# A change to a kernel

A Trainium2 kernel in raw Bass. Each change is traced through the code before it is run; then its result is given, and at the end why.

## The inputs

From the reference program:

~~~python
kernel_name = 'mk_xattn_ffn_d4_seqx_r4_f731e7'
~~~

The reference program's inputs, by name, type and shape:

~~~text
x: float32 [2, 1024, 256]
ctx_1024: float32 [2, 64, 256]
itok_BxS_8_8191: int32 [2, 1024]
itok_BxS2_1_8191: int32 [2, 64]
mask_BxSxS2_if1: int32 [2, 1024, 64]
L0_xattn_w_cq: float32 [256]
L0_xattn_b_cq: float32 []
L0_xattn_w_c: float32 [256]
L0_xattn_b_c: float32 []
L0_xattn_w_q: float32 [256]
L0_xattn_b_q: float32 []
L0_xattn_W_l: float32 [256, 1024]
L0_xattn_b_l: float32 [256]
L0_ffn_wqkv: float32 [2, 256, 1536]
L0_ffn_q_scale: float32 [2, 64]
L0_ffn_k_scale: float32 [2, 64]
L0_ffn_wo: float32 [2, 512, 256]
L0_ffn_ln_g: float32 [2, 256]
L0_ffn_ln_b: float32 [2, 256]
L0_ffn_w1: float32 [2, 256, 1364]
L0_ffn_b1: float32 [2, 1364]
L0_ffn_w2: float32 [2, 682, 256]
L0_ffn_b2: float32 [2, 256]
L1_ffn_w_router: float32 [8, 256]
L1_ffn_w_gate: float32 [512, 256]
L1_ffn_w_down: float32 [8, 256, 512]
L2_xattn_w_q: float32 [256, 256]
L2_xattn_b_q: float32 [256]
L2_xattn_w_k: float32 [256, 256]
L2_xattn_b_k: float32 [256]
L2_xattn_w_v: float32 [256, 256]
L2_xattn_b_v: float32 [256]
L2_xattn_w_o: float32 [256, 256]
L2_xattn_b_o: float32 [256]
L2_ffn_clip_x: float32 [1]
L2_ffn_clip_down: float32 [1]
L2_ffn_w_gate: float32 [704, 256]
L2_ffn_w_up: float32 [704, 256]
L2_ffn_w_down: float32 [256, 704]
L3_xattn_W_q: float32 [256, 256]
L3_xattn_W_k: float32 [256, 256]
L3_xattn_W_v: float32 [256, 256]
L3_xattn_W_o: float32 [256, 256]
L3_ffn_gate_w: float32 [256, 8]
L3_ffn_w1: float32 [8, 256, 512]
L3_ffn_w2: float32 [8, 512, 256]
~~~

## The kernel

This version passes the check below. Parts that the changes do not touch are left out, as marked.

~~~python
from contextlib import ExitStack
import numpy as np
import concourse.bass as bass
from concourse import mybir
ALU = mybir.AluOpType
ACT = mybir.ActivationFunctionType
AX = mybir.AxisListType
F32 = mybir.dt.float32
BF16 = mybir.dt.bfloat16
I32 = mybir.dt.int32
U32 = mybir.dt.uint32
P = 128
BATCH, SEQ, D = 2, 1024, 256
CTX = 64
DCH = D // P
TILES = SEQ // P
ALL_TILES = BATCH * TILES
EPS = 1e-5
MASKED = -1e30
# ... lines 20 to 22 left out
        self.sem, self.base, self.per = sem, LIFT, 0
# ... lines 24 to 26 left out
    def at(self, turn, k=1):
        return turn * self.per + (self.base + k)
    def before(self, turn, k=1):
# ... lines 30 to 32 left out
class Chain:
    def __init__(self, sem):
        self.sem = sem
    def begin(self, engine):
        self.engine, self.n = engine, 0
        engine.sem_clear(self.sem)
    def link(self, instruction):
        self.n += 1
        instruction.then_inc(self.sem, 1)
        self.engine.wait_ge(self.sem, self.n)
def memory(e, ctx, stage):
    return lambda name, shape, dt=F32: ctx.enter_context(e.nc.sbuf_tensor(f"{stage}_{name}", shape, dt))
def flat(ap):
    return ap.rearrange("p a b -> p (a b)")
def tile_of(buf, it, b):
    return flat(buf[:, bass.ds(it + b * TILES, 1), :])
# ... lines 49 to 57 left out
        self.scores_psum = new("scores_psum")
        self.max_ready = new("max_ready")
        self.probs_ready = new("probs_ready")
        self.probsT_psum = new("probsT_psum")
# ... lines 62 to 74 left out
        self.hT_ready = new("hT_ready")
        self.sq_ready = new("sq_ready")
        self.v_ready = new("v_ready")
# ... lines 78 to 84 left out
        self.mixed_psum = new("mixed_psum")
# ... lines 86 to 91 left out
        self.h2_ready = new("h2_ready")
        self.h2T_psum = new("h2T_psum")
        self.h2T_ready = new("h2T_ready")
# ... lines 95 to 97 left out
        self.bias_ready = new("bias_ready")
        self.pT_act = new("pT_act")
        self.pT_dve = new("pT_dve")
        self.hid_psum = new("hid_psum")
        self.gate_ready = new("gate_ready")
        self.ff_ready = new("ff_ready")
# ... lines 104 to 125 left out
        self.qk_psum = new("qk_psum")
# ... lines 127 to 131 left out
        self.scaled = new("scaled")
# ... lines 133 to 136 left out
def build(nc, dram, out):
    with ExitStack() as ctx:
        def sem(name):
            return ctx.enter_context(nc.semaphore(name))
        e = Env(nc, dram, out)
        sb = lambda name, shape, dt=F32: ctx.enter_context(nc.sbuf_tensor(name, shape, dt))
        e.psum = ctx.enter_context(nc.psum_tensor("banks", [P, 8, 512], F32))
        e.ps = [e.psum[:, i, :] for i in range(8)]
# ... lines 145 to 147 left out
        e.ident = sb("ident", [P, P])
        e.ident_bf = sb("ident_bf", [P, P], BF16)
# ... lines 150 to 208 left out
GROUP = ALL_TILES // GROUPS
def group_stats_dve(e, v, g):
    s, dve, own = e.s, e.chain["dve"], slice(g * GROUP, (g + 1) * GROUP)
# ... lines 212 to 219 left out
def group_stats_pool(e, p, g):
    s, own = e.s, slice(g * GROUP, (g + 1) * GROUP)
# ... lines 222 to 232 left out
    for ch in range(DCH):
        mm = pe.transpose(e.ps[bank][:, ch * P:(ch + 1) * P], e.cs[:, b, ch * P:(ch + 1) * P], e.ident[:])
# ... lines 235 to 255 left out
def pipeline(engine, order, turns, width, item, first, step, cuts=None, wait=None, depth=3):
# ... lines 257 to 275 left out
def turns_of_tiles(engine, order, first, step, depth=3):
    pipeline(engine, order, TILES, 1, lambda it, n: it, first, step, depth=depth)
def tiles(engine, order, first, step, depth=3):
    pipeline(engine, order, TILES, BATCH, Tile, first, step, depth=depth)
# ... lines 280 to 288 left out
        sb = memory(e, ctx, "l0_ffn_in")
# ... lines 290 to 296 left out
        self.mask32 = sb("mask32", [P, 3, 2 * P])
# ... lines 298 to 301 left out
        sb = memory(e, ctx, "l0_xattn_in")
# ... lines 303 to 344 left out
def l0_xattn(e, given, ffn):
    nc, s, d, ps = e.nc, e.s, e.dram, e.ps
    with ExitStack() as ctx:
        sb = memory(e, ctx, "l0_xattn")
# ... lines 349 to 361 left out
        top = sb("top", [P, BATCH])
# ... lines 363 to 394 left out
        both = (s.c_kept, s.cT_kept, s.c_ready, s.cT_psum, s.cT_ready, s.scores_psum, s.max_ready, s.probsT_psum, s.probsT_ready,
                s.mix_ready, s.out_psum, s.x_done)
# ... lines 397 to 399 left out
        C_BANK, SCORES, MIX, MIX_T, OUT, PROBS_T = 0, 1, 2, 4, 6, 7
        pair_of = lambda buf, it: buf.rearrange("p (b t) n -> p b t n", b=BATCH)[:, :, bass.ds(it, 1), :].rearrange("p b t n -> p b (t n)")
        with nc.Block() as block:
            @block.tensor
            def _(pe):
# ... lines 405 to 421 left out
                def probs_transposed(it):
                    pe.wait_ge(s.probs_ready.sem, s.probs_ready.at(it, 2))
                    pe.wait_ge(s.probsT_ready.sem, s.probsT_ready.before(it))
                    pe.transpose(ps[PROBS_T][:, 0:P], flat(a[:]), e.ident[:]).then_inc(s.probsT_psum.sem, 1)
# ... lines 426 to 440 left out
                def project(it):
                    pe.wait_ge(s.x_done.sem, s.x_done.before(it))
                    for b in range(BATCH):
                        pe.wait_ge(s.mixT_ready.sem, s.mixT_ready.at(it, b + 1))
                        own = slice(b * D, (b + 1) * D)
# ... lines 446 to 470 left out
            def _(act_):
# ... lines 472 to 476 left out
                def exp(it):
                    act_.wait_ge(s.max_ready.sem, s.max_ready.at(it))
                    act_.wait_ge(s.probsT_psum.sem, s.probsT_psum.before(it))
                    for b in range(BATCH):
                        nc.scalar.activation(a[:, b, :], ps[SCORES][:, b * CTX:(b + 1) * CTX], ACT.Exp,
                                             bias=nmax[:, bass.ds(it + b * TILES, 1)],
                                             accum_out=a_sum[:, bass.ds(it + b * TILES, 1)]).then_inc(s.probs_ready.sem, 1)
# ... lines 484 to 509 left out
            def _(v):
# ... lines 511 to 518 left out
                def maxima(it):
                    v.wait_ge(s.scores_psum.sem, s.scores_psum.at(it))
                    v.tensor_reduce(nmax[:].rearrange("p (b t) -> p b t", b=BATCH)[:, :, bass.ds(it, 1)],
                                    ps[SCORES][:, 0:BATCH * CTX].rearrange("p (b n) -> p b n", b=BATCH), AX.X, ALU.max, negate=True)\
                     .then_inc(s.max_ready.sem, 1)
                def mixed(it):
# ... lines 525 to 566 left out
        with nc.Block() as block:
# ... lines 568 to 583 left out
            def _(act_):
                act_.wait_ge(s.max_ready.sem, s.max_ready.at(0, 2))
                for b in range(BATCH):
                    ex = nc.scalar.activation(b_att[:, b * TILES:(b + 1) * TILES], nmax[:, b * TILES:(b + 1) * TILES], ACT.Exp,
                                              bias=ngtop[:, b:b + 1], scale=-1.0, accum_out=b_att_sum[:, b:b + 1])
                ex.then_inc(s.probs_ready.sem, 1)
            @block.tensor
            def _(pe):
# ... lines 592 to 594 left out
                for b in range(BATCH):
                    for ch in range(DCH):
                        for t in range(TILES):
                            k = b * TILES + t
                            mm = pe.matmul(ps[1][:, b * DCH + ch:b * DCH + ch + 1], c_all[:, k, ch * P:(ch + 1) * P],
                                           b_att[:, k:k + 1], start=(b, ch, t) == (0, 0, 0), stop=t == TILES - 1,
                                           skip_group_check=True)
# ... lines 602 to 606 left out
        with nc.Block() as block:
            @block.scalar
            def _(act_):
                with act_.Fori(0, TILES) as it:
                    for b in range(BATCH):
                        act_.wait_ge(s.out_psum.sem, s.out_psum.before(it, b + 1))
                        nc.scalar.copy(flat(e.cT[:, b, :, :]), tile_of(cT_all, it, b)).then_inc(s.cT_ready.sem, 1)
# ... lines 614 to 635 left out
HEADS, DH = 8, 64
INNER = HEADS * DH
HID = int(D * 4 * 2 / 3)
FCH = -(-HID // P)
FPAIRS = FCH // 2
FW = [min(P, HID - j * P) for j in range(FCH)]
LAYERS = 2
HALF = TILES // 2
def slot_of(head):
    return head // 4 * 4 + head % 2 * 2 + head // 2 % 2
def in_slots(ap):
# ... lines 647 to 652 stand in the diff
    with ExitStack() as ctx:
        sb = memory(e, ctx, "l0_ffn")
        wqkv, wo, w2, all_cols, all_b2, qk_scale, shift, mask32 = (ffn.wqkv, ffn.wo, ffn.w2, ffn.all_cols, ffn.all_b2, ffn.qk_scale, ffn.shift, ffn.mask32)
        y = sb("y", [P, ALL_TILES, D])
        w1 = sb("w1", [P, DCH, 2 * HID])
# ... lines 658 to 665 stand in the diff
        hT = sb("hT", [P, BATCH, 2, DCH, P + 1])
        work = sb("work", [P, BATCH, HEADS, 2 * P])
        pT = sb("pT", [P, BATCH, 2 * HEADS, P])
        ss = sb("ss", [P, BATCH, 2 * HEADS])
        rn = sb("rn", [P, BATCH, 2 * HEADS])
# ... lines 671 to 677 stand in the diff
        rden = sb("att_rden", [P, BATCH, HEADS])
        rden_wide = sb("rden_wide", [P, INNER])
# ... lines 680 to 692 left out
        with nc.Block() as block:
# ... lines 694 to 698 left out
            def _(p):
                p.memset(kT[:], 0.0)
                p.memset(vv[:], 0.0)
            @block.vector
            def _(v):
# ... lines 704 to 710 stand in the diff
        four = (s.ys_ready, s.yT_psum, s.hT_ready, s.qk_psum, s.v_psum, s.sq_ready, s.v_ready, s.ss_ready, s.norm_ready, s.q_norm_ready,
                s.rot_ready, s.qkT_psum, s.qT_ready, s.kT_ready, s.rden_ready, s.rden_wide, s.mixed_psum, s.mix_ready, s.mixT_psum,
                s.mixT_ready, s.out_psum, s.y1_ready, s.shift_psum, s.shift_var, s.shift_rstd, s.h2_ready, s.h2T_psum,
                s.h2T_ready, s.y1b_ready, s.ffn_out, s.y_done)
# ... lines 715 to 718 left out
        begin(4 * FPAIRS, s.hid_psum, s.gate_ready, s.ff_ready)
        class Item:
            def __init__(self, layer, i, q, opens=False, closes=False):
                self.opens, self.closes, self.q = opens and q < BATCH, closes, q
# ... lines 723 to 732 stand in the diff
                def item(at):
                    if at < 4:
                        return Item(layer, i, at, closes=closes)
                    return following and Item(*following, at - 4, crossing, closes or crossing)
# ... lines 737 to 759 left out
        with nc.Block() as block:
# ... lines 761 to 770 left out
            def _(p):
# ... lines 772 to 777 left out
                def norms(m):
                    p.wait_ge(s.ss_ready.sem, s.ss_ready.at(m.turn, m.k))
                    p.wait_ge(s.rot_ready.sem, s.rot_ready.at(m.turn, m.k - 2))
                    p.tensor_tensor(rn[:, m.b, HEADS:], ss[:, m.b, HEADS:], e.neg_half[:, 0:HEADS], ALU.pow).then_inc(s.norm_ready.sem, 1)
                def q_norms(m):
                    p.wait_ge(s.bias_ready.sem, s.bias_ready.at(m.turn, 4 * (m.k - 2)))
                    p.tensor_tensor(rn[:, m.b, 0:HEADS], ss[:, m.b, 0:HEADS], e.neg_half[:, 0:HEADS], ALU.pow)\
                     .then_inc(s.q_norm_ready.sem, 1)
                def widened(m):
                    p.wait_ge(s.rden_ready.sem, s.rden_ready.at(m.turn, m.k))
                    p.wait_ge(s.mixT_psum.sem, s.mixT_psum.at(m.turn, m.k - 1))
                    p.tensor_tensor(rden_wide[:].rearrange("p (h x) -> p h x", x=DH), rden[:, m.b, :].unsqueeze(2).broadcast_to((P, HEADS, DH)),
                                    e.ones[:, 0:1].unsqueeze(2).broadcast_to((P, HEADS, DH)), ALU.mult).then_inc(s.rden_wide.sem, 1)
# ... lines 791 to 802 left out
                def step(old, now, new, after):
# ... lines 804 to 815 left out
                    if old and old.closes and old.q == 3:
                        rstd_of(old.i, 3)
                layers(p, pool, lambda layer: None, first, step)
            @block.tensor
# ... lines 820 to 839 stand in the diff
                        mm.then_inc((s.qk_psum if n == 1 else s.v_psum).sem, 1)
                def qk_transposed(m):
                    pe.wait_ge(s.rot_ready.sem, s.rot_ready.at(m.turn, m.k))
                    for n, bank in enumerate((Q_T, K_T)):
                        for j in range(4):
                            mm = pe.transpose(ps[:, bank, j * P:(j + 1) * P],
# ... lines 846 to 881 stand in the diff
                                h = 2 * j + n
                                mm = pe.matmul(ps[n * DH:(n + 1) * DH, MIXED, j * P:(j + 1) * P], vv[:, m.b, c, h * DH:(h + 1) * DH],
                                               pT[:, m.b, 2 * slot_of(h) + c, :], start=(j, c) == (0, 0), stop=c == 1, skip_group_check=True)
                    mm.then_inc(s.mixed_psum.sem, 1)
                def attention_out(m):
                    pe.wait_ge(s.mix_ready.sem, s.mix_ready.at(m.turn, m.k))
                    for j in range(4):
                        mm = pe.matmul(ps[:, OUT, 0:D], oT[:, j, :],
                                       wo[:, bass.ds(m.layer, 1), j, :].rearrange("p l n -> p (l n)"), start=j == 0, stop=j == 3)
                    mm.then_inc(s.out_psum.sem, 1)
# ... lines 892 to 896 left out
                def h2_transposed(m):
                    pe.wait_ge(s.h2_ready.sem, s.h2_ready.at(m.turn, m.k))
                    for ch in range(DCH):
                        mm = pe.transpose(ps[:, H2_T, ch * P:(ch + 1) * P], h2[:, m.b, ch * P:(ch + 1) * P], e.ident[:])
                    mm.then_inc(s.h2T_psum.sem, 1)
                def ffn_up(m, pair):
                    if pair == 0:
                        pe.wait_ge(w1_loaded, m.layer * 16 + 16)
                        pe.wait_ge(s.h2T_ready.sem, s.h2T_ready.at(m.turn, m.k))
                    if pair == 1:
                        pe.wait_ge(s.y_done.sem, s.y_done.at(m.turn, m.k - 1))
                    if pair == 2:
                        pe.wait_ge(s.ff_ready.sem, s.ff_ready.at(m.turn, FPAIRS * (m.k - 1) + 1))
                    for j in (2 * pair, 2 * pair + 1):
                        for n in range(2):
                            at, to = n * HID + j * P, (2 * (j % 2) + n) * P
                            for ch in range(DCH):
                                mm = pe.matmul(ps[0:FW[j], HIDDEN[pair], to:to + P], w1[:, ch, at:at + FW[j]],
                                               h2T[:, ch, m.b, :], start=(j % 2, n, ch) == (0, 0, 0), stop=ch == DCH - 1,
                                               skip_group_check=True)
                    mm.then_inc(s.hid_psum.sem, 1)
                def ffn_down(m, pair):
                    pe.wait_ge(s.ff_ready.sem, s.ff_ready.at(m.turn, FPAIRS * (m.k - 1) + max(pair, 1) + 1))
                    for j in (2 * pair, 2 * pair + 1):
                        mm = pe.matmul(ps[:, DOWN, 0:D], ff[0:FW[j], j, :],
                                       w2[0:FW[j], bass.ds(m.layer, 1), j, :].rearrange("p l n -> p (l n)"),
                                       start=j == 0, stop=j == FCH - 1, skip_group_check=True)
                    if pair == FPAIRS - 1:
                        mm.then_inc(s.ffn_out.sem, 1)
# ... lines 926 to 963 stand in the diff
                def columns(layer):
                    at = layer * HALF
                    a.wait_ge(s.ff_ready.sem, s.ff_ready.at(at, 0))
                    act.link(nc.scalar.copy(cols[:, 2 * DCH:], flat(all_cols[:, bass.ds(layer, 1), 2 * DCH:])))
                def norm_columns(m):
                    act.link(nc.scalar.copy(cols[:, 0:2 * DCH], flat(all_cols[:, bass.ds(m.layer, 1), 0:2 * DCH])))
                    a.wait_ge(s.y1b_ready.sem, s.y1b_ready.at(m.turn, m.k - 1))
                    act.link(nc.scalar.copy(b2[:], flat(all_b2[:, bass.ds(m.layer, 1), :])))
                def copy_hT(m):
                    a.wait_ge(s.yT_psum.sem, s.yT_psum.at(m.turn, m.k))
                    a.wait_ge(s.v_psum.sem, s.v_psum.at(m.turn, m.k - 2))
# ... lines 975 to 982 stand in the diff
                    nc.scalar.activation(flat(pT[:, m.b, 0:HEADS, :]), flat(ps[:, Q:K + 1, :]), ACT.Square)\
                      .then_inc(s.sq_ready.sem, 1)
                def copy_v(m):
                    a.wait_ge(s.v_psum.sem, s.v_psum.at(m.turn, m.k))
                    a.wait_ge(s.mixed_psum.sem, s.mixed_psum.at(m.turn, m.k - 2))
                    nc.scalar.copy(vv[:, m.b, m.odd, :], ps[:, V, :]).then_inc(s.v_ready.sem, 1)
                def copy_qT(m):
                    a.wait_ge(s.qkT_psum.sem, s.qkT_psum.at(m.turn, m.k))
                    a.wait_ge(s.scores_psum.sem, s.scores_psum.at(m.turn, 4 * (m.k - 2)))
                    nc.scalar.copy(flat(qT[:, m.b, :, :]), ps[:, Q_T, :]).then_inc(s.qT_ready.sem, 1)
                def probs(m):
# ... lines 994 to 1008 stand in the diff
                    nc.scalar.copy(flat(rdenT[:]), ps[:, RDEN_T, :]).then_inc(s.mixT_ready.sem, 1)
                def affine_h2T(m):
                    a.wait_ge(s.h2T_psum.sem, s.h2T_psum.at(m.turn, m.k))
                    a.wait_ge(s.hid_psum.sem, s.hid_psum.at(m.turn, FPAIRS * (m.k - 2)))
                    for ch in range(DCH):
                        cp = nc.scalar.activation(h2T[:, ch, m.b, :], ps[:, H2_T, ch * P:(ch + 1) * P], ACT.Identity,
                                                  scale=cols[:, ch:ch + 1], bias=cols[:, DCH + ch:DCH + ch + 1])
                    cp.then_inc(s.h2T_ready.sem, 1)
                def gates(m, pair):
                    a.wait_ge(s.hid_psum.sem, s.hid_psum.at(m.turn, FPAIRS * (m.k - 1) + pair + 1))
                    a.wait_ge(s.ff_ready.sem, s.ff_ready.at(m.turn, FPAIRS * (m.k - 2) + pair + 1))
                    for j in (2 * pair, 2 * pair + 1):
                        col, of = 2 * DCH + FCH + j, (2 * (j % 2) + 1) * P
                        g = nc.scalar.activation(gate[0:FW[j], j, :], ps[0:FW[j], HIDDEN[pair], of:of + P],
                                                 ACT.Gelu, bias=cols[0:FW[j], col:col + 1])
                    g.then_inc(s.gate_ready.sem, 1)
                def load_table(func):
                    act.link(nc.scalar.activation(unused[:], zero, func))
# ... lines 1027 to 1055 stand in the diff
                def tables(layer):
                    v.wait_ge(rot_loaded, layer * 16 + 16)
                    for part in range(2):
# ... lines 1059 to 1062 left out
                def take_y(m):
                    v.wait_ge(s.y_done.sem, s.y_done.at(m.turn, m.k - 16))
                    v.wait_ge(s.y1_ready.sem, s.y1_ready.at(m.turn, m.k - 2))
                    v.tensor_copy(ys[:, m.b, :], tile_of(y, m.t, m.b)).then_inc(s.ys_ready.sem, 1)
# ... lines 1067 to 1073 left out
                def norms(m):
                    v.wait_ge(s.sq_ready.sem, s.sq_ready.at(m.turn, m.k))
                    v.wait_ge(s.q_norm_ready.sem, s.q_norm_ready.at(m.turn, m.k - 2))
                    dve.link(v.tensor_reduce(ss[:, m.b, :], flat(pT[:, m.b, 0:HEADS, :]).rearrange("p (h x) -> p h x", x=DH), AX.X, ALU.add))
# ... lines 1078 to 1084 stand in the diff
                    qk, w, table = rotary_parts(m)
                    hx = DH // 2
                    v.tensor_tensor(w[1][:, :, :, 0:hx], qk[:, :, :, hx:DH], table[1][:, :, :, 0:hx], ALU.mult)
                    dve.link(v.tensor_tensor(w[1][:, :, :, hx:DH], qk[:, :, :, 0:hx], table[1][:, :, :, hx:DH], ALU.mult))
                def rotate_sum(m):
                    _, w, _ = rotary_parts(m)
                    dve.link(v.tensor_tensor(w[0], w[0], w[1], ALU.add))
# ... lines 1092 to 1096 left out
                def copy_kT(m):
                    v.wait_ge(s.qkT_psum.sem, s.qkT_psum.at(m.turn, m.k))
                    v.wait_ge(s.scores_psum.sem, s.scores_psum.at(m.turn, 4 * (m.k - 2)))
                    v.tensor_copy(kT[:, m.b, :, m.odd, :], ps[:, K_T, :].rearrange("p (j n) -> p j n", j=4))\
                     .then_inc(s.kT_ready.sem, 1)
# ... lines 1102 to 1118 stand in the diff
                    v.reciprocal(in_heads(rden[:, m.b, :]), in_slots(den[:, m.b, :])).then_inc(s.rden_ready.sem, 1)
                def mix(m):
                    v.wait_ge(s.mixT_ready.sem, s.mixT_ready.at(m.turn, m.k))
                    v.wait_ge(s.mixed_psum.sem, s.mixed_psum.at(m.turn, m.k))
                    v.wait_ge(s.out_psum.sem, s.out_psum.at(m.turn, m.k - 1))
                    v.tensor_tensor(flat(oT[:]), ps[:, MIXED, :], flat(rdenT[:]), ALU.mult).then_inc(s.mix_ready.sem, 1)
                def add_attention(m):
# ... lines 1126 to 1134 left out
                    v.tensor_tensor(y1[:, m.b, m.odd, :], ps[:, OUT, 0:D], ys[:, m.b, :], ALU.add).then_inc(s.y1_ready.sem, 1)
                def shifted_stats(m):
                    v.wait_ge(s.y1_ready.sem, s.y1_ready.at(m.turn, m.k))
                    v.bn_stats(bn2[:, m.b, 0, :], y1[:, m.b, m.odd, 0:P])
                    v.wait_ge(s.shift_psum.sem, s.shift_psum.at(m.turn, m.k))
                    dve.link(v.bn_stats(bn2[:, m.b, 1, :], ps[:, SHIFTED, D:D + P]))
                    dve.link(v.bn_aggr(mv2[:, m.b, :], flat(bn2[:, m.b, :, :])))
                    v.tensor_scalar(ve2[:, m.b:m.b + 1], mv2[:, m.b, 1:2], EPS, None, ALU.add).then_inc(s.shift_var.sem, 1)
                def normalise_h2(m):
                    v.wait_ge(s.shift_rstd.sem, s.shift_rstd.at(m.turn, m.k))
                    v.wait_ge(s.h2T_psum.sem, s.h2T_psum.at(m.turn, m.k - 2))
                    v.tensor_scalar(h2[:, m.b, 0:P], y1[:, m.b, m.odd, 0:P], mv2[:, m.b, 0:1], rstd2[:, m.b:m.b + 1], ALU.subtract, ALU.mult)
                    v.tensor_scalar(h2[:, m.b, P:D], ps[:, SHIFTED, D:D + P], mv2[:, m.b, 0:1], rstd2[:, m.b:m.b + 1], ALU.subtract, ALU.mult)\
                     .then_inc(s.h2_ready.sem, 1)
                def gated(m, pair):
                    v.wait_ge(s.gate_ready.sem, s.gate_ready.at(m.turn, FPAIRS * (m.k - 1) + pair + 1))
# ... lines 1151 to 1156 left out
                    ins.then_inc(s.ff_ready.sem, 1)
                def add_ffn(m):
# ... lines 1159 to 1161 left out
                    v.tensor_tensor(tile_of(to, m.t, m.b), ps[:, DOWN, 0:D], y1b[:, m.b, :], ALU.add).then_inc(s.y_done.sem, 1)
                def stats_of(i, q):
                    m = Item(LAYERS - 1, i, q)
                    k = m.t + m.b * TILES
                    v.wait_ge(s.y_done.sem, s.y_done.at(m.turn, m.k))
                    dve.link(v.memset(e.bn[:, m.b, :], 0.0))
                    dve.link(v.bn_stats(e.bn[:, m.b, :], tile_of(e.x, m.t, m.b)))
                    dve.link(v.bn_aggr(e.mv[:, m.b, :], e.bn[:, m.b, :]))
                    v.tensor_tensor(flat(e.mean_var[:, bass.ds(k, 1), :]), e.mv[:, m.b, :], e.zero_eps[:], ALU.add).then_inc(s.ln_var.sem, 1)
                def first(new):
# ... lines 1172 to 1211 stand in the diff
                        stats_of(old.i, 3)
                layers(v, dve, lambda layer: None, first, step)
        end(turns, *four, s.scores_psum, s.probs_ready, s.probsT_psum, s.bias_ready, s.pT_act, s.pT_dve, s.hid_psum, s.gate_ready, s.ff_ready)
# ... lines 1215 to 1222 left out
def l1_xattn(e, *following):
    nc, s, ps = e.nc, e.s, e.ps
    dve = e.chain["dve"]
    with ExitStack() as ctx:
        sb = memory(e, ctx, "l1_xattn")
        first_mask = sb("first_mask", [P, CTX])
        mask = sb("causal", [P, TILES, CTX], BF16)
# ... lines 1230 to 1237 left out
        with nc.Block() as block:
# ... lines 1239 to 1243 left out
            def _(pe):
# ... lines 1245 to 1248 left out
                def scores(it):
                    for b in range(BATCH):
                        pe.wait_ge(s.cT_ready.sem, s.cT_ready.at(it, b + 1))
                        pe.wait_ge(s.probs_ready.sem, s.probs_ready.before(it, b + 1))
                        pe.matmul(ps[2 + b][:, 0:CTX], e.ident_bf[:], flat(mask[:, bass.ds(it, 1), :]), start=True, stop=False)
                        for ch in range(DCH):
                            mm = pe.matmul(ps[2 + b][:, 0:CTX], e.cT[:, b, ch, :], e.ctxT[:, ch, b, :], start=False, stop=ch == DCH - 1)
                        mm.then_inc(s.scores_psum.sem, 1)
                def probs_transposed(it):
                    pe.wait_ge(s.probs_ready.sem, s.probs_ready.at(it, 2))
                    pe.wait_ge(s.probsT_ready.sem, s.probsT_ready.before(it))
                    pe.transpose(ps[4][:, 0:P], flat(a[:]), e.ident[:]).then_inc(s.probsT_psum.sem, 1)
                def mix(it):
                    pe.wait_ge(s.probsT_ready.sem, s.probsT_ready.at(it))
                    for b in range(BATCH):
                        own = slice(b * CTX, (b + 1) * CTX)
# ... lines 1265 to 1280 left out
            def _(act_):
                def copy(it):
                    for b in range(BATCH):
                        copy_cT(e, act_, it, b, b, s.scores_psum)
                def exp(it):
                    for b in range(BATCH):
# ... lines 1287 to 1289 left out
                        nc.scalar.activation(a[:, b, :], ps[2 + b][:, 0:CTX], ACT.Exp, bias=nmax[:, b:b + 1],
                                             accum_out=den[:, b:b + 1]).then_inc(s.probs_ready.sem, 1)
# ... lines 1292 to 1307 left out
            def _(v):
# ... lines 1309 to 1315 left out
                def maxima(it):
                    for b in range(BATCH):
                        v.wait_ge(s.scores_psum.sem, s.scores_psum.at(it, b + 1))
                        v.wait_ge(s.probs_ready.sem, s.probs_ready.before(it, b + 1))
                        v.tensor_reduce(nmax[:, b:b + 1], ps[2 + b][:, 0:CTX], AX.X, ALU.max, negate=True)\
                         .then_inc(s.max_ready.sem, 1)
# ... lines 1322 to 1353 left out
MCH = MOE_HID // P
CAPACITY = -(-BATCH * SEQ * 5 // (EXPERTS * 4))
CHOICES = 2
ITEMS = ALL_TILES * CHOICES
# ... lines 1358 to 1366 left out
    at = np.cumsum([0] + [len(r) for r in rows])
# ... lines 1368 to 1370 left out
        sb = memory(e, ctx, stage + "_in")
# ... lines 1372 to 1382 left out
        sb = memory(e, ctx, stage)
# ... lines 1384 to 1394 left out
def route(e, ctx, stage, given, plan, n_tiles, w_gate=None):
    nc, s, ps = e.nc, e.s, e.ps
    dve = e.chain["dve"]
    sb = memory(e, ctx, stage)
# ... lines 1399 to 1411 left out
    top = sb("top", [P, CHOICES, ALL_TILES])
# ... lines 1413 to 1421 left out
    slot = sb("slot", [P, ITEMS])
# ... lines 1423 to 1425 left out
    low = sb("low", [P, ITEMS])
# ... lines 1427 to 1437 left out
    LOGITS, SUMS, PLACES, HIDDEN = 2, 3, 4, 5
# ... lines 1439 to 1632 left out
    nc, s, ps = e.nc, e.s, e.ps
    n_tiles, rows, pairs = DROPPING_TILES, plan.rows, plan.pairs
    hT = memory(e, ctx, stage)("hT", [P, 2, MCH, P])
    gathered = [e.dma_sem(f"{stage}_gathered{t}") for t in range(n_tiles)]
    scattered = e.dma_sem(f"{stage}_scattered")
    OUT = 3
# ... lines 1639 to 1689 left out
        self.turn, self.j, self.k = turn, j, j + 1
def own_experts(e, ctx, stage, plan, n_tiles, up_weight, down_weight):
    nc, s, ps = e.nc, e.s, e.ps
    dve = e.chain["dve"]
    sb = memory(e, ctx, stage)
# ... lines 1695 to 1879 left out
PARTS = 3
XH, XD = 16, 16
class Xattn(Ahead):
    def __init__(self, e, ctx, name, biased, before=None):
        sb = memory(e, ctx, name + "in")
# ... lines 1885 to 1902 left out
def cross_attention(e, name, biased, sink, given, *following):
    nc, s, ps = e.nc, e.s, e.ps
    dve = e.chain["dve"]
    with ExitStack() as ctx:
        sb = memory(e, ctx, name)
# ... lines 1908 to 1913 left out
        qT = sb("qT", [P, BATCH, DCH, P])
        V1 = sb("V1", [P, BATCH, HALF_XH, 2, XD + 1])
        MIX = XH * (XD + 1)
        probs = sb("probs", [P, BATCH, XH, CTX])
        probsT = sb("probsT", [P, BATCH, HALF_XH, P])
        top = sb("top", [P, BATCH, XH])
# ... lines 1920 to 1937 left out
            mask = sb("mask", [P, ALL_TILES, CTX], BF16)
# ... lines 1939 to 2036 left out
        BANKS = 4
# ... lines 2038 to 2069 left out
                def probs_transposed(m):
                    pe.wait_ge(s.probs_ready.sem, s.probs_ready.at(m.it, m.k))
                    for j in range(XH // 2):
                        mm = pe.transpose(ps[BANKS * m.b + 2 + j // 4][:, (j % 4) * P:(j % 4 + 1) * P],
                                          probs[:, m.b, 2 * j:2 * j + 2, :].rearrange("p h n -> p (h n)"), e.ident[:])
                    mm.then_inc(s.probsT_psum.sem, 1)
# ... lines 2076 to 2133 left out
                def copy_qT(m):
                    act_.wait_ge(s.q_psum.sem, s.q_psum.at(m.it, m.k))
                    act_.wait_ge(s.scores_psum.sem, s.scores_psum.before(m.it, m.k))
                    of = ps[BANKS * m.b][:, D:2 * D]
                    if biased:
                        nc.scalar.activation(qT[:, m.b, 0, :], of[:, 0:P], ACT.Identity, bias=bq[:, 0:1])
                        nc.scalar.activation(qT[:, m.b, 1, :], of[:, P:D], ACT.Identity, bias=bq[:, 1:2]).then_inc(s.q_ready.sem, 1)
                    else:
                        nc.scalar.copy(flat(qT[:, m.b, :, :]), of).then_inc(s.q_ready.sem, 1)
# ... lines 2143 to 2169 left out
                def maxima(m):
                    v.wait_ge(s.scores_psum.sem, s.scores_psum.at(m.it, m.k))
                    dve.link(v.tensor_reduce(top[:, m.b, :], scores_of(m), AX.X, ALU.max))
# ... lines 2173 to 2232 left out
        sb = memory(e, ctx, "l2_ffn_in")
# ... lines 2234 to 2238 left out
    nc, s, ps = e.nc, e.s, e.ps
# ... lines 2240 to 2243 left out
        sb = memory(e, ctx, "l2_ffn")
# ... lines 2245 to 2423 left out
                def copy(m):
                    act_.wait_ge(s.cT_psum.sem, s.cT_psum.at(m.turn, m.k))
                    act_.wait_ge(s.hidden_psum.sem, s.hidden_psum.before(m.turn, QCH * m.k))
                    nc.scalar.copy(xqT[:, m.slot, :, :, :].rearrange("p b c n -> p (b c n)"), ps[m.slot]).then_inc(s.cT_ready.sem, 1)
# ... lines 2428 to 2591 left out
    half = np.arange(0, DH, 2, dtype=one)
# ... lines 2593 to 2595 left out
    scale = base[None] ** ((t - SEQ // 2) / one(P // 2))[:, None]
    cos, sin = np.cos(freqs), np.sin(freqs)
    both = lambda w: np.stack([w * scale, w / scale], 1)
# ... lines 2599 to 2631 left out
    own, before, none = np.where(k <= q, 0, MASKED), np.where(k >= q, 0, MASKED), np.full((P, P), MASKED)
# ... lines 2633 to 2675 left out
~~~

## The check

Each version is built for the chip and then run in the instruction-level simulator with its race detector on. The run must end, and the outputs must be finite and agree with the reference within bounds. A version can fail by a data race, a semaphore race, a deadlock, NaN or inf, wrong values, a read of memory that it has not written, or a refusal by the build. The simulator fills memory that was never written with NaN and refuses most reads of bytes that still belong to an earlier tile.

## Change 1, to the kernel above

~~~diff
--- before.py
+++ after.py
@@ -647,6 +647,7 @@
     return ap.rearrange("p (g n a) -> p g a n", g=2, n=2)
 def in_heads(ap):
     return ap.rearrange("p (g a n) -> p g a n", g=2, n=2)
+HUGE = 3e38
 def l0_ffn(e, ffn):
     nc, s, d, ps = e.nc, e.s, e.dram, e.psum
     dve, act, pool = (e.chain[n] for n in ("dve", "act", "pool"))
@@ -658,8 +659,7 @@
         cols = sb("layer_cols", [P, 2 * DCH + 2 * FCH])
         b2 = sb("layer_b2", [P, D])
         rot = sb("rot", [P, 2, TILES, 2, DH])
-        mask_even = sb("mask_even", [P, HALF, 2 * P], BF16)
-        mask_odd = sb("mask_odd", [P, 2 * P], BF16)
+        mask_even = sb("mask_even", [P, HALF, 2 * P])
         zero = e.zero_eps[:, 0:1]
         unused = sb("unused", [P, 1])
         ys = sb("ys", [P, BATCH, D])
@@ -671,7 +671,6 @@
         qT = sb("qT", [P, BATCH, 4, P])
         kT = sb("kT", [P, BATCH, 4, 2, P])
         vv = sb("vv", [P, BATCH, 2, INNER])
-        top = sb("att_top", [P, BATCH, HEADS])
         scale = sb("att_scale", [P, BATCH, HEADS])
         bias = sb("att_bias", [P, BATCH, HEADS])
         den = sb("att_den", [P, BATCH, HEADS])
@@ -704,7 +703,6 @@
                 for k in range(ALL_TILES):
                     v.tensor_scalar(y[:, k, :], e.x[:, k, :], e.mean_var[:, k, 0:1], e.rstd[:, k:k + 1], ALU.subtract, ALU.mult)
                 v.wait_ge(ffn.loaded, ffn.all)
-                v.tensor_copy(mask_odd[:], mask32[:, 2, :])
                 for i in range(HALF):
                     v.tensor_copy(mask_even[:, i, :], mask32[:, min(i, 1), :])
         turns = LAYERS * HALF
@@ -723,10 +721,10 @@
                 self.layer, self.i, self.turn = layer, i, layer * HALF + i
                 self.odd, self.b, self.k = q // 2, q % 2, q + 1
                 self.t = i * 2 + self.odd
-        Q, K, V = 1, 2, 3
+        Q, K = 0, 1
         Q_T, K_T = 0, 1
-        RDEN_T, MIXED, OUT, SHIFTED, H2_T = 4, 5, 4, 4, 5
-        HIDDEN, DOWN, Y_T = (6, 7, 6), 7, 6
+        SCORES, RDEN_T, MIXED, OUT, SHIFTED, H2_T = 2, 2, 3, 4, 4, 5
+        V, HIDDEN, DOWN, Y_T = 6, (6, 7, 6), 7, 7
         def layers(engine, order, columns, first, step):
             def turn(layer, i, following, crossing=False, closes=False):
                 order.begin(engine)
@@ -820,20 +818,17 @@
             def _(pe):
                 pe.wait_ge(ffn.loaded, ffn.all)
                 def y_transposed(m):
-                    pe.wait_ge(s.ff_ready.sem, s.ff_ready.at(m.turn, FPAIRS * (m.k - 3)))
+                    pe.wait_ge(s.ff_ready.sem, s.ff_ready.at(m.turn, FPAIRS * (m.k - 4) + 2))
                     pe.wait_ge(s.hT_ready.sem, s.hT_ready.at(m.turn, m.k - 1))
                     pe.wait_ge(s.ys_ready.sem, s.ys_ready.at(m.turn, m.k))
                     for ch in range(DCH):
-                        mm = pe.transpose(ps[:, Y_T, ch * P:(ch + 1) * P], ys[:, m.b, ch * P:(ch + 1) * P], e.ident[:])
+                        mm = pe.transpose(ps[:, Y_T, D + ch * P:D + (ch + 1) * P], ys[:, m.b, ch * P:(ch + 1) * P], e.ident[:])
                     mm.then_inc(s.yT_psum.sem, 1)
                 def qkv(m, n):
                     if n == 0:
                         pe.wait_ge(s.hT_ready.sem, s.hT_ready.at(m.turn, m.k))
-                        pe.wait_ge(s.pT_act.sem, s.pT_act.at(m.turn, 2 * (m.k - 1)))
-                    if n == 1:
-                        pe.wait_ge(s.pT_dve.sem, s.pT_dve.at(m.turn, 2 * (m.k - 1)))
                     for ch in range(DCH):
-                        mm = pe.matmul(ps[:, Q + n, :], hT[:, m.b, m.odd, ch, 1 - ch:P + 1 - ch],
+                        mm = pe.matmul(ps[:, (Q, K, V)[n], :], hT[:, m.b, m.odd, ch, 1 - ch:P + 1 - ch],
                                        wqkv[:, bass.ds(m.layer, 1), ch, n * INNER:(n + 1) * INNER].rearrange("p l n -> p (l n)"),
                                        start=ch == 0, stop=ch == DCH - 1)
                     if n > 0:
@@ -846,36 +841,33 @@
                                               work[:, m.b, 2 * n + j // 2, (j % 2) * P:(j % 2 + 1) * P], e.ident[:])
                     mm.then_inc(s.qkT_psum.sem, 1)
                 def scores(m):
-                    pe.wait_ge(s.v_ready.sem, s.v_ready.at(m.turn, m.k))
                     pe.wait_ge(s.qT_ready.sem, s.qT_ready.at(m.turn, m.k))
                     pe.wait_ge(s.kT_ready.sem, s.kT_ready.at(m.turn, m.k))
-                    mask = (mask_odd[:].unsqueeze(1) if m.odd else mask_even[:, bass.ds(m.i, 1), :]).broadcast_to((P, 2, 2 * P))
                     for g in range(2):
-                        for n in range(2):
-                            pe.matmul(ps[:, 2 * g + n, :], e.ident_bf[:], mask, start=True, stop=True)
+                        if g == 1:
+                            pe.wait_ge(s.h2T_ready.sem, s.h2T_ready.at(m.turn, m.k - 1))
                         for half in range(2):
                             for n in range(2):
                                 own, j = slice(n * DH, (n + 1) * DH), 2 * g + half
-                                mm = pe.matmul(ps[:, 2 * g + n, half * 2 * P:(half + 1) * 2 * P], qT[own, m.b, j, :],
-                                               flat(kT[own, m.b, j, :, :]), start=False, stop=True, skip_group_check=True)
+                                mm = pe.matmul(ps[:, SCORES + 2 * g + n, half * 2 * P:(half + 1) * 2 * P], qT[own, m.b, j, :],
+                                               flat(kT[own, m.b, j, :, :]), start=True, stop=True, skip_group_check=True)
                                 if half == 1:
                                     mm.then_inc(s.scores_psum.sem, 1)
                 def probs_transposed(m):
                     for j in range(4):
                         pe.wait_ge(s.probs_ready.sem, s.probs_ready.at(m.turn, 4 * (m.k - 1) + j + 1))
                         for n in range(4):
-                            mm = pe.transpose(ps[:, j, n * P:(n + 1) * P],
+                            mm = pe.transpose(ps[:, SCORES + j, n * P:(n + 1) * P],
                                               work[:, m.b, 2 * j + n // 2, (n % 2) * P:(n % 2 + 1) * P], e.ident[:])
                         mm.then_inc(s.probsT_psum.sem, 1)
                 def mixed(m):
+                    pe.wait_ge(s.pT_dve.sem, s.pT_dve.at(m.turn, 2 * m.k))
                     pe.wait_ge(s.rden_wide.sem, s.rden_wide.at(m.turn, m.k))
-                    pe.wait_ge(s.h2_ready.sem, s.h2_ready.at(m.turn, m.k - 1))
                     for j in range(4):
                         mm = pe.transpose(ps[:, RDEN_T, j * P:(j + 1) * P], rden_wide[:, j * P:(j + 1) * P], e.ident[:])
                     mm.then_inc(s.mixT_psum.sem, 1)
-                    pe.wait_ge(s.h2T_ready.sem, s.h2T_ready.at(m.turn, m.k - 1))
+                    pe.wait_ge(s.v_ready.sem, s.v_ready.at(m.turn, m.k))
                     pe.wait_ge(s.pT_act.sem, s.pT_act.at(m.turn, 2 * m.k))
-                    pe.wait_ge(s.pT_dve.sem, s.pT_dve.at(m.turn, 2 * m.k))
                     for j in range(4):
                         for c in range(2):
                             for n in range(2):
@@ -926,38 +918,40 @@
                 def first(new):
                     y_transposed(new)
                 def step(old, now, new, after):
+                    if now:
+                        scores(now)
                     if new:
                         qkv(new, 0)
-                    if now:
-                        mixed(now)
-                    if new:
                         qkv(new, 1)
                     if now:
-                        attention_out(now)
+                        probs_transposed(now)
                     if new:
                         qkv(new, 2)
                     if now:
+                        mixed(now)
+                    if old:
+                        if new:
+                            pe.wait_ge(s.v_ready.sem, s.v_ready.at(new.turn, new.k))
+                        ffn_up(old, 0)
+                    if now:
+                        attention_out(now)
+                    if old:
+                        ffn_up(old, 1)
+                    if now:
                         shifted(now)
                     if old:
-                        ffn_up(old, 0)
-                        ffn_up(old, 1)
-                    if now:
-                        h2_transposed(now)
-                    if old:
                         ffn_up(old, 2)
-                    if new:
-                        qk_transposed(new)
-                    if old:
                         ffn_down(old, 0)
                     if after:
                         y_transposed(after)
                     if new:
-                        scores(new)
+                        qk_transposed(new)
                     if old:
                         ffn_down(old, 1)
+                    if now:
+                        h2_transposed(now)
+                    if old:
                         ffn_down(old, 2)
-                    if new:
-                        probs_transposed(new)
                 layers(pe, e.chain["pe"], lambda layer: None, first, step)
             @block.scalar
             def _(a):
@@ -975,8 +969,8 @@
                     if m.opens:
                         a.wait_ge(s.hT_ready.sem, s.hT_ready.at(m.turn, m.k - 2))
                         act.link(nc.scalar.copy(hT[:, m.b, 0, 1, 0:1], zero))
-                    nc.scalar.copy(hT[:, m.b, m.odd, :, 1:P + 1], ps[:, Y_T, 0:D].rearrange("p (c n) -> p c n", c=DCH))
-                    nc.scalar.copy(hT[:, m.b, 1 - m.odd, 1, 0:1], ps[:, Y_T, D - 1:D]).then_inc(s.hT_ready.sem, 1)
+                    nc.scalar.copy(hT[:, m.b, m.odd, :, 1:P + 1], ps[:, Y_T, D:2 * D].rearrange("p (c n) -> p c n", c=DCH))
+                    nc.scalar.copy(hT[:, m.b, 1 - m.odd, 1, 0:1], ps[:, Y_T, 2 * D - 1:2 * D]).then_inc(s.hT_ready.sem, 1)
                 def squares(m):
                     a.wait_ge(s.qk_psum.sem, s.qk_psum.at(m.turn, m.k))
                     a.wait_ge(s.mixed_psum.sem, s.mixed_psum.at(m.turn, m.k - 2))
@@ -994,15 +988,14 @@
                     for slot in range(HEADS):
                         if slot % 2 == 0:
                             a.wait_ge(s.bias_ready.sem, s.bias_ready.at(m.turn, 4 * (m.k - 1) + slot // 2 + 1))
-                        ex = nc.scalar.activation(work[:, m.b, slot, :], ps[:, slot // 2, (slot % 2) * 2 * P:(slot % 2 + 1) * 2 * P],
-                                                  ACT.Exp, bias=bias[:, m.b, slot:slot + 1], scale=scale[:, m.b, slot:slot + 1],
+                        ex = nc.scalar.activation(work[:, m.b, slot, :], work[:, m.b, slot, :], ACT.Exp, bias=bias[:, m.b, slot:slot + 1], scale=-1.0,
                                                   accum_out=den[:, m.b, slot:slot + 1])
                         if slot % 2:
                             ex.then_inc(s.probs_ready.sem, 1)
                 def copy_pT(m):
-                    for j in range(2):
+                    for j in range(2, 4):
                         a.wait_ge(s.probsT_psum.sem, s.probsT_psum.at(m.turn, 4 * (m.k - 1) + j + 1))
-                        nc.scalar.copy(flat(pT[:, m.b, 4 * j:4 * j + 4, :]), ps[:, j, :]).then_inc(s.pT_act.sem, 1)
+                        nc.scalar.copy(flat(pT[:, m.b, 4 * j:4 * j + 4, :]), ps[:, SCORES + j, :]).then_inc(s.pT_act.sem, 1)
                 def copy_rdenT(m):
                     a.wait_ge(s.mixT_psum.sem, s.mixT_psum.at(m.turn, m.k))
                     a.wait_ge(s.mix_ready.sem, s.mix_ready.at(m.turn, m.k - 1))
@@ -1027,29 +1020,30 @@
                 def first(new):
                     copy_hT(new)
                 def step(old, now, new, after):
-                    if now and now.opens and now.q == 0:
-                        norm_columns(now)
+                    if now:
+                        if now.opens and now.q == 0:
+                            norm_columns(now)
+                        probs(now)
+                    if new:
+                        squares(new)
                     if now:
                         copy_pT(now)
+                    if new:
+                        copy_v(new)
+                    if now:
                         copy_rdenT(now)
                     load_table(ACT.Gelu)
-                    if new:
-                        squares(new)
-                        copy_v(new)
                     if old:
                         gates(old, 0)
                         gates(old, 1)
-                    if now:
-                        affine_h2T(now)
-                    if old:
                         gates(old, 2)
-                    if new:
-                        copy_qT(new)
+                    load_table(ACT.Exp)
                     if after:
                         copy_hT(after)
                     if new:
-                        load_table(ACT.Exp)
-                        probs(new)
+                        copy_qT(new)
+                    if now:
+                        affine_h2T(now)
                 layers(a, act, columns, first, step)
             @block.vector
             def _(v):
@@ -1078,7 +1072,7 @@
                     v.tensor_scalar(ss[:, m.b, :], ss[:, m.b, :], 1e-24, None, ALU.max).then_inc(s.ss_ready.sem, 1)
                 def rotate_cos(m):
                     qk, w, table = rotary_parts(m)
-                    v.wait_ge(s.sq_ready.sem, s.sq_ready.at(m.turn, m.k))
+                    v.wait_ge(s.qk_psum.sem, s.qk_psum.at(m.turn, m.k))
                     v.wait_ge(s.probsT_psum.sem, s.probsT_psum.at(m.turn, 4 * (m.k - 2)))
                     v.tensor_tensor(w[0], qk, table[0], ALU.mult)
                 def rotate_sin(m):
@@ -1102,17 +1096,19 @@
                 def maxima(m):
                     v.wait_ge(s.q_norm_ready.sem, s.q_norm_ready.at(m.turn, m.k))
                     v.wait_ge(s.probs_ready.sem, s.probs_ready.at(m.turn, 4 * (m.k - 2)))
-                    v.tensor_scalar(in_slots(scale[:, m.b, :]), in_heads(rn[:, m.b, 0:HEADS]), float(DH) ** 0.5, None, ALU.mult)
-                    for j in range(4):
-                        v.wait_ge(s.scores_psum.sem, s.scores_psum.at(m.turn, 4 * (m.k - 1) + j + 1))
-                        heads = slice(2 * j, 2 * j + 2)
-                        dve.link(v.tensor_reduce(top[:, m.b, heads], ps[:, j, :].rearrange("p (n x) -> p n x", n=2), AX.X, ALU.max))
-                        v.scalar_tensor_tensor(bias[:, m.b, heads], top[:, m.b, heads], -1.0, scale[:, m.b, heads],
-                                               ALU.mult, ALU.mult).then_inc(s.bias_ready.sem, 1)
-                def copy_pT(m):
-                    for j in range(2, 4):
-                        v.wait_ge(s.probsT_psum.sem, s.probsT_psum.at(m.turn, 4 * (m.k - 1) + j + 1))
-                        v.tensor_copy(flat(pT[:, m.b, 4 * j:4 * j + 4, :]), ps[:, j, :]).then_inc(s.pT_dve.sem, 1)
+                    dve.link(v.tensor_scalar(in_slots(scale[:, m.b, :]), in_heads(rn[:, m.b, 0:HEADS]), -float(DH) ** 0.5, None, ALU.mult))
+                    mask = mask32[:, 2, :] if m.odd else flat(mask_even[:, bass.ds(m.i, 1), :])
+                    for slot in range(HEADS):
+                        if slot % 2 == 0:
+                            v.wait_ge(s.scores_psum.sem, s.scores_psum.at(m.turn, 4 * (m.k - 1) + slot // 2 + 1))
+                        own = ps[:, SCORES + slot // 2, (slot % 2) * 2 * P:(slot % 2 + 1) * 2 * P]
+                        low = v.tensor_tensor_reduce(work[:, m.b, slot, :], own, mask, scale[:, m.b, slot:slot + 1], HUGE, ALU.add, ALU.min,
+                                                     accum_out=bias[:, m.b, slot:slot + 1])
+                        if slot % 2:
+                            low.then_inc(s.bias_ready.sem, 1)
+                def copy_pT(m, j):
+                    v.wait_ge(s.probsT_psum.sem, s.probsT_psum.at(m.turn, 4 * (m.k - 1) + j + 1))
+                    v.tensor_copy(flat(pT[:, m.b, 4 * j:4 * j + 4, :]), ps[:, SCORES + j, :]).then_inc(s.pT_dve.sem, 1)
                 def reciprocals(m):
                     v.wait_ge(s.probs_ready.sem, s.probs_ready.at(m.turn, 4 * m.k))
                     v.wait_ge(s.rden_wide.sem, s.rden_wide.at(m.turn, m.k - 2))
@@ -1172,40 +1168,39 @@
                     take_y(new)
                 def step(old, now, new, after):
                     if now:
+                        maxima(now)
+                        copy_pT(now, 0)
                         reciprocals(now)
-                        copy_pT(now)
+                        copy_pT(now, 1)
                     if new and new.opens and new.q == 0:
                         tables(new.layer)
+                    if new:
+                        rotate_cos(new)
+                        norms(new)
+                        rotate_sin(new)
                     if now:
                         mix(now)
                     if new:
-                        rotate_cos(new)
-                    if now:
-                        add_attention(now)
-                    if new:
-                        norms(new)
-                    if now:
-                        shifted_stats(now)
-                    if new:
-                        rotate_sin(new)
-                    if now:
-                        normalise_h2(now)
+                        rotate_sum(new)
                     if old:
                         gated(old, 0)
                     if new:
-                        rotate_sum(new)
                         scale_k(new)
+                    if now:
+                        add_attention(now)
+                        shifted_stats(now)
                     if old:
                         gated(old, 1)
                     if after:
                         take_y(after)
+                    if now:
+                        normalise_h2(now)
                     if old:
                         gated(old, 2)
+                    if old and old.closes and old.q > 0:
+                        stats_of(old.i, old.q - 1)
                     if new:
                         copy_kT(new)
-                        maxima(new)
-                    if old and old.closes and old.q > 0:
-                        stats_of(old.i, old.q - 1)
                     if old:
                         add_ffn(old)
                     if old and old.closes and old.q == 3:
~~~

### Trace

1. Diff inventory.
- `HUGE = 3e38` is added.
- `mask_even` becomes F32 and `mask_odd` and `top` go; the odd mask is read from `mask32[:, 2, :]`.
- Banks: Q,K from 1,2 to 0,1; V from 3 to 6; new SCORES 2 to 5; RDEN_T 4 to 2; MIXED 5 to 3; Y_T 6 to 7 (columns D:2D). OUT/SHIFTED 4, H2_T 5, HIDDEN (6,7,6) and DOWN 7 are kept.
- PE: new waits in `y_transposed`, `qkv`, `scores`, `mixed`; mask matmuls removed; `scores` and `probs_transposed` move to the `now` item; `step` is reordered.
- ACT: `copy_hT` columns, in-place `probs`, `copy_pT` for j=2,3, reordered `step`.
- DVE: `rotate_cos` waits `qk_psum`; `maxima` uses `tensor_tensor_reduce`; `copy_pT` for j=0,1; reordered `step`.

2. Space. `mask_even` grows from 4·256·2 = 2048 to 4096 bytes per partition. `mask_odd` frees 512 and `top` frees 2·8·4 = 64. Net growth is 1472 bytes. The total cannot be formed because other allocations are left out.

3. Do the new maxima and Exp agree? `scale` is -8·rn. `work = (score + mask)·scale`, with its minimum in `bias`. Exp then takes `-work + bias`, which is s·|scale| minus the row maximum. A masked value is about 1e30·8·rn, below 3e38 for ordinary norms. The sign algebra holds. One operand is in PSUM and one in SBUF, so the limit of one PSUM tensor input is kept. The builder's acceptance of a [P,1] AP as scale is not settled by any printed line.

4. Is `work` free when `maxima(now)` overwrites it? It held the rotated q and k read by `qk_transposed`. `scores_psum` follows `qT_ready` and `kT_ready`, which follow `qkT_psum`. Those reads are complete. `scale` is written under `dve.link`, so its read by the next DVE instruction is ordered.

5. Banks 2 to 5, item k. `scores(k)` g=0 writes banks 2 and 3. `attention_out(k-1)` earlier on PE waited `mix_ready`, and `mix` waited `mixT_ready`, so RDEN_T and MIXED were drained. g=1 writes banks 4 and 5 after `h2T_ready.at(turn, k-1)`. That follows `h2_ready`, hence the last DVE read of SHIFTED and the ACT read of H2_T. For the first item the target is a previous-item count; for a middle item it is one per item. Within the item, bank 2 is reused after `pT_dve` 2k and bank 3 likewise; bank 4 follows `pT_act` 2k. These reuses are closed.

6. Banks 0 and 1. `qkv(new, 0..1)` follows `scores(now)`, which waited for both copies of Q_T and K_T. The removed pT waits protected transposes that now use banks 2 to 5. Writes are safe. `rotate_cos(new)`, however, now waits `qk_psum` in place of `sq_ready`, while `squares(new)` on ACT reads the same two banks. `norms` with its `sq_ready` wait comes afterwards. These are two reads of the same data, so values are unaffected, but the Trainium skill's PSUM page counts read against read on one bank and quadrant as a collision on silicon. Whether the check flags it is not printed.

7. Bank 6. `qkv(new, 2)` writes V there. Its last use was HIDDEN[2] of item k-3, whose `ffn_down(.,2)` waited `ff_ready` 3·(k-1)+3 in its own numbering. Next, `ffn_up(old, 0)` is preceded by `v_ready` of `new`, so `copy_v` has finished. With FPAIRS = 3, `ffn_up(old, 2)` waits pair 0's `ff_ready`. Bank 6 is clean.

8. Could the order deadlock in a middle step? ACT issues `probs(now)`, `squares(new)`, `copy_pT(now)`, `copy_v(new)`, `copy_rdenT(now)`, then gates. PE has issued scores, qkv 0 and 1, transposes, qkv 2 and mixed by then. DVE reaches `mix(now)` after `norms(new)`, which needs squares. `gated(old,0)` precedes `add_attention(now)`; its matmul was issued before `attention_out`. No printed cycle appears. Pool's step order is left out (804 to 815), so `scale_k` against it cannot be closed.

9. Bank 7 before the step's tail. `ffn_up(old,1)` waits `y_done` k-1, and the earlier `copy_hT` was awaited by `qkv(new,0)`. `y_transposed(after)` with after = item 5 has old = item 2. Its wait is 3·(5-4)+2 = 5, pair 1 of item 2, so HIDDEN[1] has been consumed. That count exactly matches `ffn_down(old,0)`, which waits 3·1+1+1 = 5.

10. Is the accumulation into DOWN still intact? The printed PE order is `ffn_down(old, 0)`, `y_transposed(after)`, `qk_transposed(new)`, `ffn_down(old, 1)`, ..., `ffn_down(old, 2)`. `ffn_down` uses `start=j == 0` over j = 0..5 into bank 7, columns 0:256, all 128 output partitions. After pair 0 the bank holds the sum of j=0 and j=1 with its written bits set. `y_transposed` then writes two fp32 transposes at `D + ch * P`, columns 256:512 of the same bank 7.

11. Does disjoint column space protect it? The skill's PSUM page says a first-matmul flag clears written bits across the whole 2 KiB bank on the quadrants touched. A transpose is a matmul in that sense and touches all four quadrants. The transpose call carries no start argument. It must overwrite elsewhere: `probs_transposed` writes bank 2 to 5 columns whose bits `scores` has just set, and the result must not be added. This implies that the call begins a fresh group.

12. Consequence at j=2: `start` is False and the bits in columns 0:256 are clear, so the product replaces the partial sum instead of adding. j=3, 4 and 5 then add. DOWN holds j=2..5 only, and hidden chunks 0 and 1 are lost. This occurs in every step that has both `old` and `after`; only the last steps escape. The old code had Y_T in bank 6, outside that group. `skip_group_check=True` on `ffn_down` leaves no group check for it. `add_ffn` adds the finite truncated sum to `y1b`, so the layer output is wrong.

13. A second bank 7 question: ACT `copy_hT(after)` reads columns 256:512 while PE may issue `ffn_down(old,1)` into 0:256 with no `hT_ready` wait between. The bytes are disjoint, but bank and quadrants are shared. A detector working by bank could report it; one working by bytes would not. The `ff_ready` wait is already met by `y_transposed`, so it orders nothing here.

14. Ranking. The lost partial sum is certain on every schedule and depends only on PE program order. The same-bank overlaps of steps 6 and 13 depend on the detector's granularity. The forecast is finite but wrong outputs, from the transpose's clear landing inside the open DOWN accumulation; a bank-conflict report is the main alternative.

Verdict before the run: it gives wrong values (chance of passing: 9 in 100).

### Result

The version failed with a data race.

~~~text
PsumBankConflict: PSUM bank conflict (core 0): DVE READ(banks) and the earlier Activation READ(banks) both use PSUM bank 0, partitions 0-31, and nothing orders them: the earlier instruction is Activation instruction #70 and engine DVE is only synchronized with Activation instructions through #69.
Prior Instruction I-4042 : ACT Activation wait:S[mixed_psum]>=15 out=[dt.float32@l0_ffn_pT_set:[[4096, 128], [1, 1024]]] in=[dt.float32@banks_set:[[4096, 128], [1, 1024]], 0, 1, 0] func=ActivationFunctionType.Square  update:S[sq_ready]++1
Current Instruction I-5238 : DVE TensorTensor wait:S[probsT_psum]>=20 out=[dt.float32@l0_ffn_work_set:[[4096, 128], [1, 1024]]] in=[dt.float32@banks_set:[[4096, 128], [1, 1024]], dt.float32@l0_ffn_rot_set:[[2048, 128], [64, 2], [0, 8], [1, 64]]] op=AluOpType.mult 
~~~

## Trying a fix

Step 6 already found the reported fault: the DVE `TensorTensor` is `rotate_cos`, the Activation `Square` is `squares`, and DVE is synchronized only through #69, so read #70 of bank 0 is unordered. The `sq_ready` wait must return. Steps 10 to 13 name the same slip in bank 7: `y_transposed(after)` must precede the whole DOWN group, which must also wait for `copy_hT(after)`.

~~~diff
--- before.py
+++ after.py
@@ -942,5 +942,4 @@
                     if old:
                         ffn_up(old, 2)
-                        ffn_down(old, 0)
                     if after:
                         y_transposed(after)
@@ -948,4 +947,7 @@
                         qk_transposed(new)
                     if old:
+                        if after:
+                            pe.wait_ge(s.hT_ready.sem, s.hT_ready.at(after.turn, after.k))
+                        ffn_down(old, 0)
                         ffn_down(old, 1)
                     if now:
@@ -1073,5 +1075,5 @@
                 def rotate_cos(m):
                     qk, w, table = rotary_parts(m)
-                    v.wait_ge(s.qk_psum.sem, s.qk_psum.at(m.turn, m.k))
+                    v.wait_ge(s.sq_ready.sem, s.sq_ready.at(m.turn, m.k))
                     v.wait_ge(s.probsT_psum.sem, s.probsT_psum.at(m.turn, 4 * (m.k - 2)))
                     v.tensor_tensor(w[0], qk, table[0], ALU.mult)
~~~

`rotate_cos` now follows the ACT reads of banks 0 and 1. The transposes into bank 7 finish and are read before `ffn_down(old, 0)` opens DOWN, so neither the cleared bits nor the shared bank remains. ACT reaches `copy_hT(after)` after gates whose matmuls PE has already issued, so the new wait closes no printed cycle. The left-out Pool order remains the risk. Chance of passing: 77 in 100.

The patched version failed with a data race.

~~~text
RaceCondition: Single-core race (core 0)
WRITE(l0_ffn_layer_cols) without proper synchronization with prior op READ(l0_ffn_layer_cols) which is Activation instruction #491, but this WRITE is only synchronized with Activation instructions through #489.
Prior Instruction I-4644 : ACT Activation wait:S[hid_psum]>=58 out=[dt.float32@l0_ffn_h2T_set+128:[[512, 128], [1, 128]]] in=[dt.float32@banks_set+2560:[[4096, 128], [1, 128]], dt.float32@l0_ffn_layer_cols_set+2:[[16, 128], [1, 1]], dt.float32@l0_ffn_layer_cols_set:[[16, 128], [1, 1]], 0] func=ActivationFunctionType.Identity 
Current Instruction I-4646 : ACT TensorCopy out=[dt.float32@l0_ffn_layer_cols_set:[[16, 128], [1, 4]]] in=[dt.float32@l0_ffn_in_ffn_cols_set+16:[[32, 128], [1, 4]]]  update:S[act_order]++1
~~~

### A second try, on top of the first

The bank 0 conflict is gone, and a fault that it hid now shows. The message sets an ACT `TensorCopy` into columns 0 to 3 of `layer_cols`, the first copy of `norm_columns`, against Activation #491, which reads columns 0 and 2 as scale and bias: `affine_h2T` of the preceding item. ACT is synchronized only through #489. The reordered ACT `step` makes `affine_h2T(now)` its last printed work, while `norm_columns` opens the next step. Before, `probs` and its waits stood between them. The copy must follow `h2T_ready` at `m.k - 1`. The call also belongs directly before `copy_pT(now)`, after `probs(now)` as in the kernel, so that its `y1b_ready` wait cannot hold back the exponentials; `copy_rdenT` and `affine_h2T` of `now` still follow it.

~~~diff
--- before.py
+++ after.py
@@ -963,4 +963,5 @@
                     act.link(nc.scalar.copy(cols[:, 2 * DCH:], flat(all_cols[:, bass.ds(layer, 1), 2 * DCH:])))
                 def norm_columns(m):
+                    a.wait_ge(s.h2T_ready.sem, s.h2T_ready.at(m.turn, m.k - 1))
                     act.link(nc.scalar.copy(cols[:, 0:2 * DCH], flat(all_cols[:, bass.ds(m.layer, 1), 0:2 * DCH])))
                     a.wait_ge(s.y1b_ready.sem, s.y1b_ready.at(m.turn, m.k - 1))
@@ -1024,10 +1025,10 @@
                 def step(old, now, new, after):
                     if now:
-                        if now.opens and now.q == 0:
-                            norm_columns(now)
                         probs(now)
                     if new:
                         squares(new)
                     if now:
+                        if now.opens and now.q == 0:
+                            norm_columns(now)
                         copy_pT(now)
                     if new:
~~~

The second activation of `affine_h2T` raises `h2T_ready`, so the wait covers both column reads before the copy. That count is already demanded by `scores(now)`, whose maxima feed `probs(now)`, so it adds no new dependency. `mixT_ready` of `now` still orders the new `b2` before the attention sum. The remaining risk is another layer-crossing hazard or a Pool order in the left-out lines, first reached after this point. Chance of passing: 77 in 100.

The patched version passed the check.

The pass confirms that both reported races are gone in the patched version, which was not run on a chip. The tries cure them. `scores(now)` already demands the count of the explicit `h2T_ready` wait. The patch gives up the `rotate_cos` read beside the Square, and `ffn_down(old, 0)` ahead of `y_transposed(after)`. Try 1 says "the same slip in bank 7"; steps 10 to 12 name a lost sum, and step 13 a shared bank.

## Why change 1 failed

The rule of the first fault comes from the message and the Trainium skill's PSUM page: two engines on one bank and quadrant must be ordered, reads against reads included. The kernel before the change held `rotate_cos` behind `sq_ready`.

The rule of the second comes from its message: program order on ACT does not by itself order a write of `cols` after an earlier read. Before the change, `copy_qT(new)` stood between `affine_h2T` and `probs(new)`. Its `qT_ready` came back to ACT through `scores`, `maxima` and the `bias_ready` waits of `probs`, ahead of the next step's `norm_columns`. The reordered step put the copy directly behind the read. The patched order has a return path again through `h2T_ready`.

A chip would be harmed by the first fault whenever the reads overlap. The skill's page reports a collision error for a ScalarE read with a VectorE read, and mostly wrong data for colliding readers.

The trace in hindsight. Step 6 found the exact pair and named the collision on silicon, but played down its effect: "These are two reads of the same data, so values are unaffected". The skill's PSUM page says otherwise, since colliding reads mostly return wrong data. It also left open whether the check flags the overlap; the result shows that it does, as a data race.

Step 14 ranked wrongly. A lost partial sum shows only when outputs are compared, while the race detector stops the run first. Step 13's doubt about granularity is answered in part: this detector reports by bank and partition range, so `copy_hT(after)` reading bank 7 beside `ffn_down(old, 1)` is likely a further conflict.

The fault of steps 10 to 12, the transpose's clear inside the open DOWN sum, is likely real and rests on an inferred start flag. Neither bank 7 fault was seen in a run, because the first try moved the group and added its wait together with the `sq_ready` repair.

Step 1 listed the reordered ACT `step`, and step 8 followed it only for a middle item. The second race lies at a layer crossing, where `norm_columns` runs. The counts in steps 7 and 9 recompute correctly. Step 1 counts `qkv` among the functions with new waits, but the diff only removes two waits there.

To carry over. When a wait on another reader's completion is relaxed to the producer's semaphore, check whether two engines can now read one PSUM bank and quadrant together. Treat read against read as a conflict, and rank it ahead of wrong values seen only at the end of the run. When a step is reordered, also check the items that open a layer, and each write that has lost the waits between it and an earlier read of the same bytes on its own engine.
